# A change to a kernel

A Trainium2 kernel in raw Bass. Each change is traced through the code before it is run; then its result is given, and at the end why.

## The inputs

From the reference program:

~~~python
kernel_name = 'mk_conv_preact_d2_conv_nhwc64_81653b'
_drawn_inputs = setup_inputs
def setup_inputs(seed: int = 0):
    np.random.seed(seed)
    _w = jnp.asarray
    def _rec_inputs():
        import jax
        import jax.numpy as jnp
        _gk = jax.random.key(seed)
        x = -0.000125 + 0.9999 * jax.random.normal(jax.random.fold_in(_gk, 1), (8, 256, 256, 64), jnp.float32)
        return x
    x = _rec_inputs()
    def _L0_conv_setup():
        import jax, jax.numpy as jnp
        import numpy as np
        B, H, W, C = (8, 256, 256, 64)
        M1, M2 = (32, 32)
        SCALE = 1.0 / (C * C)
        def _compl_mul2d(inp, weights):
            return jnp.einsum('bxyi,ioxy->bxyo', inp, weights)
        key = jax.random.key(seed)
        ku, k1, k2, k3, k4 = jax.random.split(key, 5)
        u = jax.random.normal(ku, (B, H, W, C), dtype=jnp.float32)
        wshape = (C, C, M1, M2)
        w_pos_r = SCALE * jax.random.normal(k1, wshape, dtype=jnp.float32)
        w_pos_i = SCALE * jax.random.normal(k2, wshape, dtype=jnp.float32)
        w_neg_r = SCALE * jax.random.normal(k3, wshape, dtype=jnp.float32)
        w_neg_i = SCALE * jax.random.normal(k4, wshape, dtype=jnp.float32)
        return {'u': u, 'w_pos_r': w_pos_r, 'w_pos_i': w_pos_i, 'w_neg_r': w_neg_r, 'w_neg_i': w_neg_i}
    _L0_conv_all = _L0_conv_setup()
    _L0_conv_in = {k: v for k, v in _L0_conv_all.items() if k in ('w_pos_r', 'w_pos_i', 'w_neg_r', 'w_neg_i', )}
    del _L0_conv_all
    def _L1_conv_setup():
        import jax, jax.numpy as jnp
        import numpy as np
        from jax import lax
        N, H, W, C_IN = (16, 112, 112, 64)
        C_OUT, KSIZE, STRIDE, PAD = (64, 3, 1, 1)
        key = jax.random.key(seed)
        kx, kw = jax.random.split(key)
        x = jax.random.normal(kx, (N, H, W, C_IN), dtype=jnp.float32)
        fan_in = KSIZE * KSIZE * C_IN
        fan_out = KSIZE * KSIZE * C_OUT
        std = np.sqrt(2.0 / (fan_in + fan_out)).astype(np.float32)
        kernels = jax.random.normal(kw, (C_OUT, KSIZE, KSIZE, C_IN), dtype=jnp.float32) * std
        return {'x': x, 'kernels': kernels, 'mode': 0}
    _L1_conv_all = _L1_conv_setup()
    _L1_conv_in = {k: v for k, v in _L1_conv_all.items() if k in ('kernels', )}
    del _L1_conv_all
    return {
        "x": x,
        "L0_conv_w_pos_r": _L0_conv_in["w_pos_r"],
        "L0_conv_w_pos_i": _L0_conv_in["w_pos_i"],
        "L0_conv_w_neg_r": _L0_conv_in["w_neg_r"],
        "L0_conv_w_neg_i": _L0_conv_in["w_neg_i"],
        "L1_conv_kernels": _L1_conv_in["kernels"],
    }
def setup_inputs(seed=0):
    import zlib
    import numpy as np
    out = dict(_drawn_inputs(seed))
    spreads = {}
    factors = {'L0_conv_w_pos_r': 64.0,
     'L0_conv_w_pos_i': 64.0,
     'L0_conv_w_neg_r': 64.0,
     'L0_conv_w_neg_i': 64.0}
    for name, (base, spread) in spreads.items():
        noise = np.random.default_rng([zlib.crc32(name.encode()), seed]).standard_normal(out[name].shape)
        drawn = base * np.exp(spread * noise) if base else spread * noise
        out[name] = jnp.asarray(drawn.astype(out[name].dtype))
    for name, factor in factors.items():
        out[name] = (out[name] * factor).astype(out[name].dtype)
    return out
~~~

## The kernel

This version passes the check below. Parts that the changes do not touch are left out, as marked.

~~~python
import numpy as np
import concourse.bass as bass
from concourse import mybir
from contextlib import ExitStack
F32 = mybir.dt.float32
F32R = mybir.dt.float32r
F16 = mybir.dt.float16
ALU = mybir.AluOpType
ACT = mybir.ActivationFunctionType
AX = mybir.AxisListType
P = 128
B, H, W, C = 8, 256, 256, 64
NKX, NKY = 64, 32
# ... lines 14 to 17 left out
RC = 16
CPI = H // RC
NCH = B * CPI
GIVEN = 1
WSCALE = 8192.0
CW = {}
# ... lines 24 to 29 left out
def constants():
# ... lines 31 to 56 left out
    put("diag2", (k % C == np.arange(C)[None, :]))
# ... lines 58 to 61 left out
class Chain:
    def __init__(self, eng, sem, before, steps):
        self.eng, self.sem, self.before, self.steps, self.n = eng, sem, before, steps, 0
    def __call__(self, ins):
        self.n += 1
        ins.then_inc(self.sem, 1)
        self.eng.wait_ge(self.sem, self.before + self.n)
    def end(self):
        assert self.n == self.steps, self.n
def program(nc, x, w_pos_r, w_pos_i, w_neg_r, w_neg_i, ker, cst_in, out):
    modes_x = nc.dram_tensor("modes_x", [B, P, NKX * NKY], F32, kind="Internal").ap()
    modes_o = nc.dram_tensor("modes_o", [3, B, NKX, NKY * C], F32, kind="Internal").ap()
    with ExitStack() as ctx:
        sb = lambda name, shape, dt=F32: ctx.enter_context(nc.sbuf_tensor(name, shape, dt))
        sem = lambda name: ctx.enter_context(nc.semaphore(name))
        ps = ctx.enter_context(nc.psum_tensor("ps", [P, 8, 512], F32))
        cst = sb("cst", [P, NCONST])
        con = lambda name: cst[:, CW[name][0]:CW[name][1]]
# ... lines 80 to 86 stand in the diff
        fi_hi = sb("fi_hi", [P, W], F32R)
        fi_lo = sb("fi_lo", [P, W], F32R)
        setup(nc, cst_in, ker, ps, cst, con, ones, halves, taps, w_sq, fi_hi, fi_lo)
        phase_a(nc, x, modes_x, ps, con, cst_in[0:1, 0:8], ident, ones, mean0, dev0)
        phase_m(nc, (w_pos_r, w_pos_i), (w_neg_r, w_neg_i), modes_x, modes_o, ps, con, cst_in[0:1, 0:8], dev0)
        phase_b(nc, x, out, modes_x, modes_o, ps, con, cst_in[0:1, 0:8], ident, ones, halves, taps, w_sq, mean0, dev0, fi_hi, fi_lo)
def setup(nc, cst_in, ker, ps, cst, con, ones, halves, taps, w_sq, fi_hi, fi_lo):
    with ExitStack() as ctx:
# ... lines 95 to 100 stand in the diff
        block = ctx.enter_context(nc.Block())
        @block.sync
        def _(sync):
            sync.dma_start(cst[:, :], cst_in).then_inc(consts_in, 16)
            for r in range(2):
                sync.dma_start(kw[:, :, r, :], ker.rearrange("o y x i -> o (y x) i")).then_inc(kernels_in, 16)
        @block.tensor
        def _(pe):
            pe.wait_ge(consts_in, 16)
            pe.wait_ge(kernels_in, 32)
            ident64 = con("ident")[0:C, 0:C]
            for tap in range(9):
                last = nc.tensor.transpose(ps[:, tap // 8, (tap % 8) * C:(tap % 8 + 1) * C],
                                           kw[:, tap, :, :].rearrange("o r i -> o (r i)"), ident64)
            last.then_inc(turned, 1)
            pe.wait_ge(squared, 1)
            pe.wait_ge(filled, 2)
            nc.tensor.matmul(ps[:, 2, 0:1], halves[:, :], w_part[:, :], start=True, stop=True).then_inc(summed, 1)
        @block.vector
# ... lines 120 to 139 stand in the diff
            nc.vector.tensor_tensor(fi_lo[:, :], con("fi"), fi_hi[:, :].bitcast(F32), ALU.subtract)
            dve.wait_ge(summed, 1)
            nc.vector.tensor_copy(w_sq[:, :], ps[:, 2, 0:1])
def phase_a(nc, x, modes_x, ps, con, con_in, ident, ones, mean0, dev0):
    NX = 8
    CB = 4
    CG = 16
    KB = 8
    NTR, NHG, NKB = C // CB, C // CG, NKY // KB
    x_v = x.rearrange("b (n r) (p j) c -> (b n) p r (j c)", r=RC, j=2)
    with ExitStack() as ctx:
        sb = lambda name, shape, dt=F32: ctx.enter_context(nc.sbuf_tensor(name, shape, dt))
        sem = lambda name: ctx.enter_context(nc.semaphore(name))
        xt = sb("a_xt", [P, NX, RC, 2 * C])
        sq = sb("a_sq", [P, 2, RC * 2 * C])
        acc = sb("a_acc", [P, RC * 2 * C])
# ... lines 156 to 159 left out
        xh = sb("a_xh", [P, NKY, C])
        xc = sb("a_xc", [P, NKX, NKY])
        tmp = sb("a_tmp", [P, 8])
        seed = sb("a_seed", [1, 8])
        x_in = [sem(f"x_in{u}") for u in range(NX)]
        dft_done, dft_evac = sem("dft_done"), sem("dft_evac")
        sq_done, sq_used = sem("sq_done"), sem("sq_used")
        turned, gh_evac = sem("gw_turned"), sem("gh_evac")
        hdft_done, xh_evac = sem("hdft_done"), sem("xh_evac")
        mode_turned, xc_evac = sem("mode_turned"), sem("xc_evac")
        red_ready, sums_done, stats_step = sem("red_ready"), sem("sums_done"), sem("stats_step")
        xc_ready, xc_stored = sem("xc_ready"), sem("xc_stored")
        acc_summed, acc_cleared = sem("acc_summed"), sem("acc_cleared")
# ... lines 173 to 177 left out
        def _(sync):
            def load(n, u):
                for half in (slice(0, RC // 2), slice(RC // 2, RC)):
                    sync.dma_start(xt[:, u, half, :], x_v[n][:, half]).then_inc(x_in[u], 16)
# ... lines 182 to 189 left out
        def _(pe):
            with pe.Fori(0, B) as b:
                with pe.Fori(0, CPI // NX) as t:
                    for u in range(NX):
                        pe.wait_ge(x_in[u], (b * (CPI // NX) + t) * 32 + 32)
                        pe.wait_ge(dft_evac, b * CPI + t * NX + (u + 1))
# ... lines 196 to 201 left out
                pe.wait_ge(dft_evac, b * CPI + (CPI + 2))
# ... lines 203 to 230 left out
        def _(act):
            with act.Fori(0, B) as b:
                with act.Fori(0, CPI // NX) as t:
                    for u in range(NX):
                        act.wait_ge(x_in[u], (b * (CPI // NX) + t) * 32 + 32)
                        act.wait_ge(sq_used, b * CPI + t * NX + (u + 1))
                        nc.scalar.activation(sq[:, u % 2, :], xt[:, u, :, :].rearrange("p r e -> p (r e)"),
                                             ACT.Square).then_inc(sq_done, 1)
                act.wait_ge(hdft_done, b * NHG + GIVEN)
                for q in range(NTR):
                    act.wait_ge(turned, b * NTR + (q + 1) + GIVEN)
                    nc.scalar.activation(gh[:, CB * q:CB * (q + 1), :].rearrange("p c k -> p (c k)"),
                                         ps[:, 2 + q % 2, :], ACT.Copy).then_inc(gh_evac, 1)
                act.wait_ge(xc_stored, b * 16 + 16)
                for q in range(NKB):
                    act.wait_ge(mode_turned, b * NKB + (q + 1) + GIVEN)
                    bank = ps[:, 6 + q % 2, :].rearrange("p (y f k) -> p f k y", y=KB // 2, f=2)
# ... lines 248 to 253 left out
        def _(dve):
# ... lines 255 to 259 left out
            for i, s in enumerate((hdft_done, turned, sums_done, mode_turned)):
                nc.vector.memset(tmp[:, 4 + i:5 + i], 0.0).then_inc(s, GIVEN)
            nc.vector.memset(acc[:, :], 0.0).then_inc(acc_cleared, 1)
            with dve.Fori(0, B) as b:
                with dve.Fori(0, CPI // NX) as t:
                    for u in range(NX):
                        if u == 0:
                            dve.wait_ge(turned, b * NTR + GIVEN)
                            dve.wait_ge(acc_cleared, b + 1)
                        dve.wait_ge(dft_done, b * CPI + t * NX + (u + 1))
                        nc.vector.tensor_copy(gw[:, :, bass.ds(t * (8 * NX) + 8 * u, 8)],
                                              ps[:, u % 2, :].rearrange("p (r c) -> p c r", c=C)).then_inc(dft_evac, 1)
                        dve.wait_ge(sq_done, b * CPI + t * NX + (u + 1))
                        dve.wait_ge(sq_used, b * CPI + t * NX + (u + 2))
                        nc.vector.tensor_tensor(acc[:, :], acc[:, :], sq[:, u % 2, :], ALU.add).then_inc(sq_used, 1)
                dve.wait_ge(sq_used, b * CPI + (CPI + 2))
                dve.wait_ge(sums_done, b + GIVEN)
                nc.vector.tensor_reduce(red[:, :], acc[:, :].rearrange("p (m g e) -> p g m e", g=C // GRP, e=GRP),
                                        AX.XY, ALU.add).then_inc(acc_summed, 1)
# ... lines 279 to 283 left out
                dve.wait_ge(mode_turned, b * NKB + GIVEN)
                for q in range(NHG):
                    dve.wait_ge(hdft_done, b * NHG + (q + 1) + GIVEN)
                    nc.vector.tensor_copy(xh[:, :, CG * q:CG * (q + 1)],
                                          ps[:, 4 + q % 2, :].rearrange("p (c y) -> p y c", c=CG)).then_inc(xh_evac, 1)
                dve.wait_ge(sums_done, b + 1 + GIVEN)
# ... lines 290 to 299 left out
        def _(pool):
            pool.dma_start(seed[:, :], con_in).then_inc(xc_stored, 16)
# ... lines 302 to 304 left out
            pool.wait_ge(xc_stored, B * 16 + 16)
def phase_m(nc, w_pos, w_neg, modes_x, modes_o, ps, con, con_in, dev0):
    KC = 4
    NM = NKX // KC
    MC = KC * NKY
    TQ = 4
    KT = NKY // TQ
    with ExitStack() as ctx:
        sb = lambda name, shape, dt=F32: ctx.enter_context(nc.sbuf_tensor(name, shape, dt))
        sem = lambda name: ctx.enter_context(nc.semaphore(name))
# ... lines 315 to 318 left out
        seed = sb("m_seed", [1, 2, 8])
        rstd = sb("m_rstd", [P, 6, B])
        w_in = [sem(f"w_in{u}") for u in range(2)]
        xs_in = [sem(f"xs_in{u}") for u in range(2)]
        s_ready, o_done, o_evac, norm_step = sem("s_ready"), sem("o_done"), sem("o_evac"), sem("norm_step")
        var_ready, sqrt_done = sem("m_var_ready"), sem("m_sqrt_done")
        o_stored = [sem(f"o_stored{u}") for u in range(2)]
# ... lines 326 to 331 left out
        def _(sync):
# ... lines 333 to 338 left out
            with sync.Fori(0, HALF // 2 - 1) as t:
                for u in range(2):
                    sync.wait_ge(o_done, t * (2 * KC) + (KC * (u + 1) + KC) + GIVEN)
                    load(0, t * 2 + (u + 2), t * 2 + (u + 2), u)
            with sync.Fori(0, HALF // 2) as t:
                for u in range(2):
                    sync.wait_ge(o_done, t * (2 * KC) + (KC * (HALF + u - 1) + KC) + GIVEN)
# ... lines 346 to 361 left out
        def _(dve):
            nc.vector.memset(rstd[:, 5, 0:1], 0.0).then_inc(o_done, KC + GIVEN)
            nc.vector.memset(rstd[:, 5, 1:2], 0.0).then_inc(o_evac, 8)
# ... lines 365 to 368 left out
            nc.vector.memset(rstd[:, 5, 0:1], 0.0).then_inc(var_ready, 1)
# ... lines 370 to 378 left out
            with dve.Fori(0, NM // 2) as t:
                for u in range(2):
                    dve.wait_ge(xs_in[u], t * 16 + 16)
                    dve.wait_ge(o_done, t * (2 * KC) + KC * u + GIVEN)
                    cols = lambda q: st[:, u, :, q * B:(q + 1) * B].rearrange("p m b -> p b m")
                    scale = lambda row: rstd[:, row, :].unsqueeze(2).broadcast_to([P, B, MC])
                    nc.vector.tensor_tensor(cols(0), xs[:, u, :, :], scale(1), ALU.mult)
                    nc.vector.tensor_tensor(cols(2), xs[:, u, :, :], scale(2), ALU.mult)
                    nc.vector.tensor_tensor(cols(1)[C:P], xs[0:C, u, :, :], scale(0)[0:C], ALU.mult)
                    nc.vector.tensor_tensor(cols(1)[0:C], xs[C:P, u, :, :], scale(0)[C:P], ALU.mult).then_inc(s_ready, 1)
        @block.scalar
        def _(act):
            for u in range(2):
                act.dma_start(seed[:, u, :], con_in).then_inc(o_stored[u], 16)
            act.wait_ge(var_ready, 1)
            nc.scalar.activation(rstd[:, 4, :], rstd[:, 3, :], ACT.Sqrt).then_inc(sqrt_done, 1)
            with act.Fori(0, NM // 2) as t:
                for u in range(2):
                    act.wait_ge(o_stored[u], t * 64 + 16)
                    for k in range(KC):
                        act.wait_ge(o_done, t * (2 * KC) + (KC * u + k + 1 + KC) + GIVEN)
                        nc.scalar.activation(ot[:, u, k, :], ps[:, KC * u + k, :], ACT.Copy).then_inc(o_evac, 1)
                    act.wait_ge(o_evac, t * (2 * KC) + (KC * u + KC + 8))
                    for tq in range(TQ):
                        act.dma_start(o_v[t * 2 + u, tq], ot[32 * tq:32 * tq + 3 * B, u, :, :]).then_inc(o_stored[u], 16)
            for u in range(2):
                act.wait_ge(o_stored[u], NM // 2 * 64 + 16)
def phase_b(nc, x, out, modes_x, modes_o, ps, con, con_in, ident, ones, halves, taps, w_sq, mean0, dev0, fi_hi, fi_lo):
    RB = 8
# ... lines 408 to 416 stand in the diff
    x_v = x.rearrange("b (n r) (p j) c -> b n p j r c", r=RC, j=2)
    out_v = out.rearrange("b (n r) (p j) c -> b n p r (j c)", r=RB, j=2)
    with ExitStack() as ctx:
        sb = lambda name, shape, dt=F32: ctx.enter_context(nc.sbuf_tensor(name, shape, dt))
        sem = lambda name: ctx.enter_context(nc.semaphore(name))
# ... lines 422 to 444 stand in the diff
        part_ready, group_done, var_ready, sd_ready = map(sem, ("part_ready", "group_done", "b_var_ready", "sd_ready"))
# ... lines 446 to 457 stand in the diff
                for j in range(2):
                    sync.dma_start(xt[:, u, j, :, :], x_v[b, n][:, j]).then_inc(x_in[u], 16)
            def body(b, it, last=False):
                for kk in range(BB):
# ... lines 462 to 470 stand in the diff
                for form in range(2):
                    for ri in range(2):
                        sync.dma_start(om[NKX * ri:NKX * ri + NKX, form, :, :].rearrange("p y o -> p (y o)"),
                                       modes_o[form + ri, b]).then_inc(om_in, 16)
                sync.wait_ge(part_ready, b + GIVEN)
                sync.dma_start(xm[:, :, :].rearrange("p k y -> p (k y)"), modes_x[b]).then_inc(xm_in, 16)
                sync.wait_ge(y_done, b * NY + YG)
                for u in range(2):
                    load_x(b, u, u)
# ... lines 480 to 487 stand in the diff
                u = (n // 4) % 2
# ... lines 489 to 499 stand in the diff
                    for jj in range(2):
                        j = 1 - jj
                        nc.tensor.matmul(ps[:, bank, k * W + jj * P:k * W + (jj + 1) * P],
                                         xt[:, u, j, r:r + 2, :].rearrange("p r c -> p (r c)"), ident, is_transpose=True,
                                         start=(k == 0 and jj == 0), stop=False, skip_group_check=True)
                for k in range(2):
# ... lines 506 to 540 stand in the diff
                        if not (last and n >= 2 * BB):
                            y_bank(b, it, n)
# ... lines 543 to 556 stand in the diff
                pe.wait_ge(var_ready, b + 1)
                nc.tensor.matmul(ps[:, CV + 1, 0:1], halves[:, :], col["var"], start=True, stop=True).then_inc(sig_done, 1)
                pe.wait_ge(mean_ready, b + 1)
                nc.tensor.matmul(ps[:, CV + 2, 0:C], ones[:, :], diag[:, :], start=True, stop=True).then_inc(mrow_done, 1)
                pe.wait_ge(om_fixed, b + 1)
                for q in range(NTB):
# ... lines 563 to 565 left out
                    else:
                        pe.wait_ge(t_lo, b * NTB + (q - 3))
                    for i in range(2):
                        for half in range(2):
                            c = 2 * q + i + half * (C // 2)
                            last = nc.tensor.matmul(ps[64 * half:64 * half + 64, Y0 + q % 4, i * H:(i + 1) * H],
                                                    om[:, :, :, c].rearrange("p f y -> p (f y)"), con("eh"),
                                                    start=True, stop=True)
                    last.then_inc(t_done, 1)
                for n in range(3):
                    y_bank(b, 0, n)
                body(b, 0, first=True)
                with pe.Fori(1, NIT - 1) as it:
# ... lines 579 to 596 stand in the diff
                act.wait_ge(w_ready, b + GIVEN)
                for q in range(NOT):
                    act.wait_ge(oc_turned, b * NOT + (q + 1))
                    bank = ps[:, Y0 + q, :].rearrange("p (y f k) -> p f k y", y=4, f=2)
                    for f in range(2):
                        last = nc.scalar.activation(oc[C * f:C * f + C, :, 8 * q:8 * q + 8:2], bank[0:C, f, :, :], ACT.Copy)
                    last.then_inc(oc_even, 1)
                act.wait_ge(var_ready, b + 1)
# ... lines 605 to 611 stand in the diff
                        c = 2 * q + half * (C // 2)
                        last = nc.scalar.activation(
                            th[64 * half:64 * half + 64, :, c:c + 2],
                            ps[64 * half:64 * half + 64, Y0 + q % 4, :].rearrange("p (c h) -> p h c", c=2), ACT.Copy)
# ... lines 616 to 621 stand in the diff
                with act.Fori(1, NIT - 1) as it:
                    body(b, it)
                body(b, NIT - 1, last=True)
# ... lines 625 to 655 stand in the diff
                    bank = ps[:, Y0 + q, :].rearrange("p (y f k) -> p f k y", y=4, f=2)
                    for f in range(2):
                        last = v.tensor_copy(oc[C * f:C * f + C, :, 8 * q + 1:8 * q + 8:2], bank[C:P, f, :, :])
                    last.then_inc(oc_odd, 1)
                dve.wait_ge(oc_even, b * NOT + NOT)
                dve.wait_ge(oc_odd, b * NOT + NOT)
                dve.wait_ge(xm_in, b * 16 + 16)
                step = Chain(dve, bstep, b * STEPS, STEPS)
                rest = work[:, 0:NKX * (NKY - 1)].rearrange("p (k y) -> p k y", k=NKX)
                ky0 = work[:, 0:NKX]
                step(v.scalar_tensor_tensor(rest, xm[:, :, 1:], 2.0, oc[:, :, 1:], ALU.mult, ALU.add))
                step(v.scalar_tensor_tensor(rest, rest, 1.0, oc[:, :, 1:], ALU.mult, ALU.mult, accum_out=col["a_rest"]))
                step(v.scalar_tensor_tensor(ky0, xm[:, :, 0], 4.0, oc[:, :, 0], ALU.mult, ALU.add))
                step(v.scalar_tensor_tensor(ky0, ky0, 1.0, oc[:, :, 0], ALU.mult, ALU.mult, accum_out=col["a_ky0"]))
                step(v.scalar_tensor_tensor(work[:, 0:31], oc[:, 1:32, 0], 2.0, oc[:, 63:32:-1, 0],
                                            ALU.mult, ALU.mult, accum_out=col["a_mirror"]))
                step(v.tensor_tensor(col["a_dc"], oc[:, 0, 0:1], oc[:, 0, 0:1], ALU.mult))
                step(v.tensor_tensor(col["w1"], col["a_mirror"], col["a_dc"], ALU.add))
                step(v.tensor_tensor(col["w1"], col["w1"], con("sgnh"), ALU.mult))
                step(v.scalar_tensor_tensor(col["w2"], col["a_ky0"], 0.5, col["w1"], ALU.mult, ALU.add))
                step(v.scalar_tensor_tensor(col["part"], col["a_rest"], 2.0, col["w2"], ALU.mult, ALU.add))
                step(v.tensor_tensor(col["dc"], oc[:, 0, 0:1], xm[:, 0, 0:1], ALU.add))
                v.memset(sc[:, 23:24], 0.0).then_inc(part_ready, 1)
                dve.wait_ge(group_done, b + 1)
                step(v.tensor_scalar(col["mean_d"], ps[:, CV, 1:2], 1.0 / NORM, None, ALU.mult))
                step(v.tensor_tensor(col["mean"], col["mean_d"], mean0[:, bass.ds(b, 1)], ALU.add))
                step(v.scalar_tensor_tensor(col["w1"], ps[:, CV, 0:1], 1.0 / NPIX, dev0[:, bass.ds(b, 1)], ALU.mult, ALU.add))
                step(v.tensor_tensor(col["w2"], col["mean_d"], col["mean_d"], ALU.mult))
                step(v.scalar_tensor_tensor(col["w1"], col["w1"], 1.0 / NORM, col["w2"], ALU.mult, ALU.subtract))
                step(v.tensor_scalar(col["var"], col["w1"], 0.0, EPS, ALU.max, ALU.add))
                v.tensor_scalar(diag[:, :], con("diag_top"), col["mean"], None, ALU.mult).then_inc(mean_ready, 1)
                v.memset(sc[:, 23:24], 0.0).then_inc(var_ready, 1)
                dve.wait_ge(mrow_done, b + 1)
                step(v.tensor_copy(mrow[:, :], ps[:, CV + 2, 0:C]))
                step(v.scalar_tensor_tensor(om[0:1, 0, 0, :], mrow[0:1, :], float(-NPIX), om[0:1, 0, 0, :], ALU.mult, ALU.add))
                step(v.scalar_tensor_tensor(om[NKX:NKX + 1, 1, 0, :], mrow[NKX:NKX + 1, :], float(NPIX),
                                            om[NKX:NKX + 1, 1, 0, :], ALU.mult, ALU.add))
                v.memset(sc[:, 23:24], 0.0).then_inc(om_fixed, 1)
                dve.wait_ge(sig_done, b + 1)
                step(v.tensor_tensor(col["fro"], ps[:, CV + 1, 0:1], w_sq[:, :], ALU.add))
                v.memset(sc[:, 23:24], 0.0).then_inc(fro_ready, 1)
                dve.wait_ge(sd_ready, b + 1)
                step(v.reciprocal(col["w1"], col["sd"]))
                step(v.tensor_tensor(col["w1"], col["w1"], col["var"], ALU.mult))
                step(v.tensor_tensor(col["w1"], col["w1"], col["sd"], ALU.add))
                step(v.tensor_scalar(col["sigma"], col["w1"], 0.5, None, ALU.mult))
                step(v.reciprocal(col["rstd"], col["sigma"]))
                dve.wait_ge(froot_ready, b + 1)
# ... lines 704 to 719 stand in the diff
                for q in range(NTB):
                    dve.wait_ge(t_hi, b * NTB + (q + 1))
                    for half in range(2):
                        c = 2 * q + half * (C // 2)
                        mine, other = slice(64 * half, 64 * half + 64), slice(64 * (1 - half), 64 * (1 - half) + 64)
                        last = v.tensor_tensor(th[other, :, c:c + 2],
                                               ps[mine, Y0 + q % 4, :].rearrange("p (c h) -> p h c", c=2),
# ... lines 727 to 747 stand in the diff
    from concourse.bass_utils import run_bass_kernel_spmd
    nc = bacc.Bacc("TRN2", target_bir_lowering=False, num_devices=1)
    arrays, args = {}, []
    for name in _INS:
        arrays[name] = np.ascontiguousarray(inputs[name])
# ... lines 753 to 755 left out
    out = nc.dram_tensor("out", (B, H, W, C), F32, kind="ExternalOutput").ap()
# ... lines 757 to 759 left out
~~~

## The check

Each version is built for the chip and then run in the instruction-level simulator with its race detector on. The run must end, and the outputs must be finite and agree with the reference within bounds. A version can fail by a data race, a semaphore race, a deadlock, NaN or inf, wrong values, a read of memory that it has not written, or a refusal by the build. The simulator fills memory that was never written with NaN and refuses most reads of bytes that still belong to an earlier tile. The race detector takes semaphore waits and drains, with what follows from them, as order. Queue order serves between TensorE's matmuls and transposes, except in the row-tile case below; on another engine it does not order a compute instruction's write after an earlier compute instruction's read, whatever the distance. It also counts as data races, when nothing orders them, two engines on one PSUM bank and 32-partition quadrant, reads included; two matmuls from different row tiles of one tiling mode into one bank and quadrant; and two Pool instructions in which different Q7 cores both read or both write the same 16 partitions, the cores being counted from each operand's start partition. A wait on an engine's compute instruction covers its earlier compute instructions. Most reads of SBUF or PSUM bytes last written under another tensor's name are refused, padding included.

## Change 1, to the kernel above

~~~diff
--- before.py
+++ after.py
@@ -80,7 +80,7 @@
         ident = con("ident")
         ones = sb("ones", [P, P])
         halves = sb("halves", [P, P])
-        taps = sb("taps", [P, 3, 4, C])
+        taps = sb("taps", [P, 4, 4, C])
         w_sq = sb("w_sq", [P, 1])
         mean0 = sb("mean0", [P, B])
         dev0 = sb("dev0", [P, B])
@@ -95,6 +95,7 @@
         kw = ctx.enter_context(nc.sbuf_tensor("kw", [C, 9, 2, C], F32))
         w_part = ctx.enter_context(nc.sbuf_tensor("w_part", [P, 1], F32))
         w_junk = ctx.enter_context(nc.sbuf_tensor("w_junk", [P, 3 * 4 * C], F32))
+        raw = ctx.enter_context(nc.sbuf_tensor("raw_taps", [P, 3, 4 * C], F32))
         sem = lambda name: ctx.enter_context(nc.semaphore(name))
         consts_in, kernels_in, filled, turned, squared, summed, split = map(
             sem, ("consts_in", "kernels_in", "filled", "turned", "w_squared", "w_summed", "fi_split"))
@@ -120,20 +121,30 @@
         def _(dve):
             nc.vector.memset(ones[:, :], 1.0).then_inc(filled, 1)
             nc.vector.memset(halves[:, :], 0.5).then_inc(filled, 1)
-            nc.vector.memset(taps[:, :, :, :], 0.0).then_inc(filled, 1)
+            nc.vector.memset(raw[:, :, :], 0.0).then_inc(filled, 1)
             dve.wait_ge(filled, 3)
             dve.wait_ge(turned, 1)
             for dx in range(3):
                 for r in range(2):
                     for q in range(r, r + 3):
                         tap = (r + 2 - q) * 3 + dx
-                        last = nc.vector.tensor_copy(taps[C * r:C * r + C, dx, q, :],
+                        last = nc.vector.tensor_copy(raw[C * r:C * r + C, dx, C * q:C * q + C],
                                                      ps[C * r:C * r + C, tap // 8, (tap % 8) * C:(tap % 8 + 1) * C])
             last.then_inc(filled, 1)
             dve.wait_ge(filled, 4)
-            flat = taps[:, :, :, :].rearrange("p a b c -> p (a b c)")
+            flat = raw[:, :, :].rearrange("p a e -> p (a e)")
             nc.vector.scalar_tensor_tensor(w_junk[:, :], flat, 1.0, flat, ALU.mult, ALU.mult,
                                            accum_out=w_part[:, :]).then_inc(squared, 1)
+            part = lambda i: taps[:, i, :, :].rearrange("p q o -> p (q o)")
+            nc.vector.tensor_copy(part(0), raw[:, 0, :])
+            nc.vector.tensor_copy(part(1), raw[:, 2, :]).then_inc(squared, 1)
+            dve.wait_ge(squared, 2)
+            nc.vector.tensor_tensor(raw[:, 0, :], raw[:, 0, :], raw[:, 2, :], ALU.add).then_inc(filled, 1)
+            dve.wait_ge(filled, 5)
+            nc.vector.tensor_scalar(raw[:, 0, :], raw[:, 0, :], 0.5, None, ALU.mult).then_inc(filled, 1)
+            dve.wait_ge(filled, 6)
+            nc.vector.scalar_tensor_tensor(part(2), raw[:, 1, :], 0.5, raw[:, 0, :], ALU.mult, ALU.add)
+            nc.vector.scalar_tensor_tensor(part(3), raw[:, 1, :], 0.5, raw[:, 0, :], ALU.mult, ALU.subtract)
             dve.wait_ge(consts_in, 16)
             nc.vector.tensor_copy(fi_hi[:, :], con("fi")).then_inc(split, 1)
             dve.wait_ge(split, 1)
@@ -408,9 +419,13 @@
     NB = H // RB
     BB = 4
     NIT = NB // BB
+    OB = 2
     NY = H // 4
     RING = 16
-    ZW = W + 4
+    ZW = W + 2
+    PH = P
+    PARTS = (2, 3, 0, 1)
+    NP = len(PARTS)
     NOT = NKY // 8
     NTB = C // 4
     Y0, CV = 0, 4
@@ -422,23 +437,26 @@
         om = sb("b_om", [P, 2, NKY, C])
         xm = sb("b_xm", [P, NKX, NKY])
         oc = sb("b_oc", [P, NKX, NKY])
-        work = sb("b_work", [P, NKX * NKY])
-        sc = sb("b_sc", [P, 32])
+        sc = sb("b_sc", [P, 36])
         th = sb("b_th", [P, H, C], F32R)
-        ts = sb("b_ts", [P, 2, RC, C], F32R)
+        ts = sb("b_ts", [P, 4, RB, C], F32R)
+        yb = sb("b_yb", [P, 4, 2, ZW])
+        vb = sb("b_vb", [P, 4, 2, NP, PH])
+        work = vb[:, 0:2, :, :, :].rearrange("p s k v e -> p (s k v e)")
+        wf = vb[:, 2, :, :, :].rearrange("p k v e -> p (k v e)").rearrange("p (v q o) -> p v q o", v=NP, q=4)
         xt = sb("b_xt", [P, 2, 2, RC, C])
-        zh = sb("b_zh", [P, RING, ZW], F16)
-        zl = sb("b_zl", [P, RING, ZW], F16)
-        wf = sb("b_wf", [P, 3, 4, C])
-        wh = sb("b_wh", [P, 3, 4, C], F16)
-        wl = sb("b_wl", [P, 3, 4, C], F16)
+        zh = sb("b_zh", [P, RING, NP, PH], F16)
+        zl = sb("b_zl", [P, RING, NP, PH], F16)
+        wh = sb("b_wh", [P, NP, 4, C], F16)
+        wl = sb("b_wl", [P, NP, 4, C], F16)
+        ab = sb("b_ab", [P, RB * C])
         diag = sb("b_diag", [P, C])
-        seed = sb("b_seed", [1, BB, 8])
+        seed = sb("b_seed", [1, OB, 8])
         mrow = sb("b_mrow", [P, C])
-        ob = sb("b_ob", [P, BB, RB, 2 * C])
+        ob = sb("b_ob", [P, OB, RB, 2 * C])
         col = {n: sc[:, i:i + 1] for i, n in enumerate(
             ("a_rest", "a_ky0", "a_mirror", "a_dc", "part", "dc", "mean", "mean_d", "var", "sd", "sigma", "rstd",
-             "w1", "w2", "fro", "froot", "f", "inv_f", "sigma_f", "w3"))}
+             "w1", "w2", "fro", "froot", "f", "inv_f", "sigma_f", "neg_inv_f"))}
         om_in, xm_in = sem("om_in"), sem("xm_in")
         x_in = [sem(f"bx_in{u}") for u in range(2)]
         oc_turned, oc_even, oc_odd = sem("oc_turned"), sem("oc_even"), sem("oc_odd")
@@ -446,12 +464,14 @@
         sig_done, fro_ready, froot_ready = map(sem, ("sig_done", "fro_ready", "froot_ready"))
         w_ready, mean_ready, mrow_done, om_fixed = map(sem, ("w_ready", "mean_ready", "mrow_done", "om_fixed"))
         t_done, t_hi, t_lo, ts_ready = map(sem, ("t_done", "t_hi", "t_lo", "ts_ready"))
-        y_done, z_hi, z_lo, conv_done, out_evac = map(sem, ("y_done", "z_hi", "z_lo", "conv_done", "out_evac"))
-        out_stored = [sem(f"out_stored{u}") for u in range(BB)]
+        y_done, y_evac, v_sum, v_diff = map(sem, ("y_done", "y_evac", "v_sum", "v_diff"))
+        z_hi, z_lo, conv_done, out_evac = map(sem, ("z_hi", "z_lo", "conv_done", "out_evac"))
+        out_stored = [sem(f"out_stored{u}") for u in range(OB)]
         bstep, cleared = sem("bstep"), sem("cleared")
         block = ctx.enter_context(nc.Block())
         YG = 8
-        STEPS = 35
+        SLOT = 4
+        STEPS = 36
         @block.sync
         def _(sync):
             def load_x(b, n, u):
@@ -462,9 +482,9 @@
                     if kk % 2 == 0 and not last:
                         sync.wait_ge(y_done, b * NY + it * (2 * BB) + (2 * kk + 4 + YG))
                         load_x(b, it * 2 + (kk // 2 + 2), kk // 2)
-                    sync.wait_ge(out_evac, b * (2 * NB) + it * (2 * BB) + 2 * (kk + 1) + GIVEN)
-                    sync.dma_start(out_v[b, it * BB + kk], ob[:, kk, :, :]).then_inc(out_stored[kk], 16)
-            for u in range(BB):
+                    sync.wait_ge(out_evac, b * (NP * NB) + it * (NP * BB) + NP * (kk + 1) + NP)
+                    sync.dma_start(out_v[b, it * BB + kk], ob[:, kk % OB, :, :]).then_inc(out_stored[kk % OB], 16)
+            for u in range(OB):
                 sync.dma_start(seed[:, u, :], con_in).then_inc(out_stored[u], 16)
             with sync.Fori(0, B) as b:
                 sync.wait_ge(t_done, b * NTB + GIVEN)
@@ -480,8 +500,8 @@
                 with sync.Fori(0, NIT - 1) as it:
                     body(b, it)
                 body(b, NIT - 1, last=True)
-            for u in range(BB):
-                sync.wait_ge(out_stored[u], B * NIT * 16 + 16)
+            for u in range(OB):
+                sync.wait_ge(out_stored[u], B * (NB // OB) * 16 + 16)
         @block.tensor
         def _(pe):
             def y_bank(b, it, n):
@@ -489,11 +509,11 @@
                 if n % 4 == 0:
                     uses = b * (CPI // 2) + it + (n // 8)
                     pe.wait_ge(x_in[u], uses * 32 + 32)
-                    pe.wait_ge(ts_ready, b * CPI + it * 2 + (n // 4 + 1) + GIVEN)
+                pe.wait_ge(ts_ready, b * NB + it * BB + (n // 2 + 1) + GIVEN)
                 if isinstance(it, int) and 2 * BB * it + n < 4:
                     pe.wait_ge(t_lo, b * NTB + NTB)
                 else:
-                    pe.wait_ge(z_lo, b * NY + it * (2 * BB) + (n - 3) + GIVEN)
+                    pe.wait_ge(y_evac, b * NY + it * (2 * BB) + (n - 3) + GIVEN)
                 bank = Y0 + n % 4
                 for k in range(2):
                     r = (n % 4) * 4 + 2 * k
@@ -506,35 +526,30 @@
                     r = (n % 4) * 4 + 2 * k
                     for f in (fi_hi, fi_lo):
                         last = nc.tensor.matmul(ps[:, bank, k * W:(k + 1) * W],
-                                                ts[:, u, r:r + 2, :].rearrange("p r c -> p (r c)"), f[:, :],
+                                                ts[:, (n // 2) % 4, r % RB:r % RB + 2, :].rearrange("p r c -> p (r c)"), f[:, :],
                                                 start=False, stop=(f is fi_lo and k == 1), skip_group_check=True)
                 last.then_inc(y_done, 1)
             def conv_block(b, it, kk, first, last_block):
-                k_done = b * NB + it * BB + kk
-                pe.wait_ge(z_lo, b * NY + it * (2 * BB) + (2 * kk + (2 if last_block else 3)) + GIVEN)
+                done = b * (NP * NB) + it * (NP * BB) + NP * kk
+                pe.wait_ge(z_lo, b * NY + it * (2 * BB) + (2 * kk + (2 if last_block else 3)) + SLOT)
                 if first:
                     pe.wait_ge(w_ready, b + 1 + GIVEN)
-                if isinstance(it, int) and BB * it + kk < 2:
-                    pe.wait_ge(out_evac, b * (2 * NB) + GIVEN)
-                else:
-                    pe.wait_ge(out_evac, k_done * 2 - 2 + GIVEN)
                 pairs = range(4 * kk - (0 if first else 1), 4 * kk + (4 if last_block else 5))
-                for j in range(2):
-                    bank = CV + 2 * (kk % 2) + j
-                    n, total = 0, 9 * len(pairs)
-                    for dx in range(3):
-                        at = ((0, 1 + P, 1), (1 + P, 1, 2 + P))[j][dx]
-                        for z, w in ((zh, wh), (zl, wh), (zh, wl)):
-                            for pair in sorted(pairs, key=lambda q: not 4 * kk <= q < 4 * kk + 4):
-                                row = 2 * pair - 1 - RB * kk
-                                q0, q1 = max(0, -row), min(4, RB - row)
-                                last = nc.tensor.matmul(
-                                    ps[:, bank, (row + q0) * C:(row + q1) * C],
-                                    z[:, pair % RING, at:at + P],
-                                    w[:, dx, q0:q1, :].rearrange("p q o -> p (q o)"),
-                                    start=(n == 0), stop=(n == total - 1), skip_group_check=True)
-                                n += 1
-                last.then_inc(conv_done, 1)
+                pairs = sorted(pairs, key=lambda q: not 4 * kk <= q < 4 * kk + 4)
+                for i, part in enumerate(PARTS):
+                    pe.wait_ge(out_evac, done + i + 1)
+                    n, total = 0, 3 * len(pairs)
+                    for z, w in ((zh, wh), (zl, wh), (zh, wl)):
+                        for pair in pairs:
+                            row = 2 * pair - 1 - RB * kk
+                            q0, q1 = max(0, -row), min(4, RB - row)
+                            last = nc.tensor.matmul(
+                                ps[:, CV + i, (row + q0) * C:(row + q1) * C],
+                                z[:, pair % RING, part, :],
+                                w[:, part, q0:q1, :].rearrange("p q o -> p (q o)"),
+                                start=(n == 0), stop=(n == total - 1), skip_group_check=True)
+                            n += 1
+                    last.then_inc(conv_done, 1)
             def body(b, it, first=False, last=False):
                 for kk in range(BB):
                     for n in (2 * kk + 3, 2 * kk + 4):
@@ -543,14 +558,14 @@
                     conv_block(b, it, kk, first and kk == 0, last and kk == BB - 1)
             with pe.Fori(0, B) as b:
                 pe.wait_ge(om_in, b * 64 + 64)
-                pe.wait_ge(z_lo, b * NY + GIVEN)
+                pe.wait_ge(y_evac, b * NY + GIVEN)
                 for q in range(NOT):
                     for i in range(4):
                         ky = 8 * q + 2 * i
                         last = nc.tensor.transpose(ps[:, Y0 + q, i * P:(i + 1) * P],
                                                    om[:, 0, ky:ky + 2, :].rearrange("p y c -> p (y c)"), ident)
                     last.then_inc(oc_turned, 1)
-                pe.wait_ge(out_evac, b * (2 * NB) + GIVEN)
+                pe.wait_ge(out_evac, b * (NP * NB) + NP)
                 pe.wait_ge(part_ready, b + 1 + GIVEN)
                 nc.tensor.matmul(ps[:, CV, 0:1], con("pair_all"), col["part"], start=True, stop=True)
                 nc.tensor.matmul(ps[:, CV, 1:2], con("pair_re"), col["dc"], start=True, stop=True).then_inc(group_done, 1)
@@ -579,18 +594,34 @@
                     body(b, it)
                 body(b, NIT - 1, last=True)
         def z_slot(t, n):
-            return t[:, (2 * n) % RING:(2 * n) % RING + 2, 1:1 + W]
+            return t[:, (2 * n) % RING:(2 * n) % RING + 2, :, :].rearrange("p k v e -> p (k v e)")
+        def v_slot(n):
+            return vb[:, n % 4, :, :, :].rearrange("p k v e -> p (k v e)")
         def y_order(nit_last):
             return [[n for n in (2 * kk + 3, 2 * kk + 4) if not (nit_last and n >= 2 * BB)] for kk in range(BB)]
         @block.scalar
         def _(act):
+            def rows(b, it, m):
+                act.wait_ge(y_done, b * NY + it * (2 * BB) + (2 * m + 2))
+                nc.scalar.activation(ts[:, m % 4, :, :], th[:, bass.ds(it * (BB * RB) + m * RB, RB), :].bitcast(F32), ACT.Copy)\
+                    .then_inc(ts_ready, 1)
+            def take_y(b, it, n):
+                act.wait_ge(y_done, b * NY + it * (2 * BB) + (n + 1 + YG))
+                for s in (v_sum, v_diff):
+                    act.wait_ge(s, b * NY + it * (2 * BB) + (n + 1))
+                nc.scalar.activation(yb[:, n % 4, :, 1:1 + W], ps[:, Y0 + n % 4, :].rearrange("p (k w) -> p k w", k=2),
+                                     ACT.Copy, scale=col["rstd"]).then_inc(y_evac, 1)
             def high(b, it, n, blocks):
-                act.wait_ge(y_done, b * NY + it * (2 * BB) + (n + 1 + YG))
-                act.wait_ge(conv_done, blocks + GIVEN)
-                nc.scalar.activation(z_slot(zh, n), ps[:, Y0 + n % 4, :].rearrange("p (k w) -> p k w", k=2),
-                                     ACT.Copy, scale=col["rstd"]).then_inc(z_hi, 1)
+                for s in (v_sum, v_diff):
+                    act.wait_ge(s, b * NY + it * (2 * BB) + (n + 1 + SLOT))
+                act.wait_ge(conv_done, blocks * NP + GIVEN)
+                nc.scalar.activation(z_slot(zh, n), v_slot(n), ACT.Copy).then_inc(z_hi, 1)
             def body(b, it, first=False, last=False):
                 for kk, banks in enumerate(y_order(last)):
+                    if not (last and kk + 3 >= BB):
+                        rows(b, it, kk + 3)
+                    for n in banks:
+                        take_y(b, it, n)
                     for n in banks:
                         high(b, it, n, b * NB if first and kk == 0 else b * NB + it * BB + (kk - 1))
             with act.Fori(0, B) as b:
@@ -605,7 +636,7 @@
                 nc.scalar.activation(col["sd"], col["var"], ACT.Sqrt).then_inc(sd_ready, 1)
                 act.wait_ge(fro_ready, b + 1)
                 nc.scalar.activation(col["froot"], col["fro"], ACT.Sqrt).then_inc(froot_ready, 1)
-                act.wait_ge(ts_ready, b * CPI + GIVEN)
+                act.wait_ge(ts_ready, b * NB + GIVEN)
                 for q in range(NTB):
                     act.wait_ge(t_done, b * NTB + (q + 1) + GIVEN)
                     for half in range(2):
@@ -616,6 +647,11 @@
                     last.then_inc(t_hi, 1)
                 act.wait_ge(w_ready, b + 1 + GIVEN)
                 act.wait_ge(cleared, 1)
+                act.wait_ge(t_lo, b * NTB + NTB)
+                for m in range(3):
+                    rows(b, 0, m)
+                for n in range(3):
+                    take_y(b, 0, n)
                 for n in range(3):
                     high(b, 0, n, b * NB)
                 body(b, 0, first=True)
@@ -625,31 +661,53 @@
         @block.vector
         def _(dve):
             v = nc.vector
+            def sums(b, it, n):
+                dve.wait_ge(y_evac, b * NY + it * (2 * BB) + (n + 1 + GIVEN))
+                dve.wait_ge(z_lo, b * NY + it * (2 * BB) + (n + 1))
+                even, odd = yb[:, n % 4, :, 1 + PH:1 + W], yb[:, n % 4, :, 1:1 + PH]
+                v.tensor_tensor(vb[:, n % 4, :, 2, :], even, odd, ALU.add)
+                v.tensor_tensor(vb[:, n % 4, :, 3, :], even, odd, ALU.subtract).then_inc(v_sum, 1)
             def low(b, it, n):
                 dve.wait_ge(z_hi, b * NY + it * (2 * BB) + (n + 1))
-                v.scalar_tensor_tensor(z_slot(zl, n), ps[:, Y0 + n % 4, :].rearrange("p (k w) -> p k w", k=2),
-                                       col["rstd"], z_slot(zh, n), ALU.mult, ALU.subtract).then_inc(z_lo, 1)
-            def take(b, it, kk):
-                dve.wait_ge(conv_done, b * NB + it * BB + (kk + 1) + GIVEN)
-                dve.wait_ge(out_stored[kk], (b * NIT + it) * 16 + 16)
-                for j in range(2):
-                    v.scalar_tensor_tensor(ob[:, kk, :, C * j:C * j + C],
-                                           ps[:, CV + 2 * (kk % 2) + j, :].rearrange("p (r o) -> p r o", o=C),
-                                           col["inv_f"], mrow[:, :].unsqueeze(1).broadcast_to([P, RB, C]),
+                v.tensor_tensor(z_slot(zl, n), v_slot(n), z_slot(zh, n), ALU.subtract).then_inc(z_lo, 1)
+            def take(b, it, kk, i):
+                done = b * (NP * NB) + it * (NP * BB) + NP * kk
+                dve.wait_ge(conv_done, done + (i + 1) + GIVEN)
+                bank = ps[:, CV + i, :].rearrange("p (r o) -> p r o", o=C)
+                m1 = ab[:, :].rearrange("p (r o) -> p r o", o=C)
+                even, odd = ob[:, kk % OB, :, 0:C], ob[:, kk % OB, :, C:2 * C]
+                if i == 0:
+                    v.scalar_tensor_tensor(m1, bank, col["inv_f"], mrow[:, :].unsqueeze(1).broadcast_to([P, RB, C]),
                                            ALU.mult, ALU.add).then_inc(out_evac, 1)
+                elif i == 1:
+                    dve.wait_ge(out_stored[kk % OB], (b * (NB // OB) + it * (BB // OB) + kk // OB) * 16 + 16)
+                    dve.wait_ge(out_evac, done + NP + 1)
+                    v.scalar_tensor_tensor(even, bank, col["inv_f"], m1, ALU.mult, ALU.add)
+                    v.scalar_tensor_tensor(odd, bank, col["neg_inv_f"], m1, ALU.mult, ALU.add).then_inc(out_evac, 1)
+                else:
+                    dve.wait_ge(out_evac, done + NP + 2)
+                    side, scale = ((even, col["inv_f"]), (odd, col["neg_inv_f"]))[i - 2]
+                    v.scalar_tensor_tensor(side, bank, scale, side, ALU.mult, ALU.add).then_inc(out_evac, 1)
             def body(b, it, first=False, last=False):
                 for kk, banks in enumerate(y_order(last)):
+                    if not (first and kk == 0):
+                        take(b, it - 1 if kk == 0 else it, (kk - 1) % BB, 3)
                     for n in banks:
+                        sums(b, it, n)
+                    take(b, it, kk, 0)
+                    for n in banks[:1]:
                         low(b, it, n)
-                    if not (first and kk == 0):
-                        take(b, it - 1 if kk == 0 else it, (kk - 1) % BB)
+                    take(b, it, kk, 1)
+                    for n in banks[1:]:
+                        low(b, it, n)
+                    take(b, it, kk, 2)
             v.memset(sc[:, 23:24], 0.0).then_inc(y_done, YG)
-            for i, s in enumerate((t_done, part_ready, z_lo, out_evac, w_ready, ts_ready, conv_done)):
-                v.memset(sc[:, 24 + i:25 + i], 0.0).then_inc(s, GIVEN)
-            for z in (zh, zl):
-                v.memset(z[:, :, 0:1], 0.0)
-                v.memset(z[:, :, 1 + W:], 0.0)
-            v.memset(sc[:, 22:23], 0.0).then_inc(cleared, 1)
+            for i, (s, given) in enumerate(((t_done, GIVEN), (part_ready, GIVEN), (w_ready, GIVEN), (ts_ready, GIVEN),
+                                            (conv_done, GIVEN), (y_evac, GIVEN), (out_evac, NP),
+                                            (z_lo, SLOT), (v_sum, SLOT), (v_diff, SLOT))):
+                v.memset(sc[:, 24 + i:25 + i], 0.0).then_inc(s, given)
+            v.memset(yb[:, :, :, 0:1], 0.0)
+            v.memset(yb[:, :, :, 1 + W:], 0.0).then_inc(cleared, 1)
             with dve.Fori(0, B) as b:
                 for q in range(NOT):
                     dve.wait_ge(oc_turned, b * NOT + (q + 1))
@@ -704,16 +762,18 @@
                 step(v.reciprocal(col["w2"], col["froot"]))
                 step(v.tensor_scalar(col["f"], col["w2"], WSCALE, None, ALU.mult))
                 step(v.reciprocal(col["inv_f"], col["f"]))
-                step(v.tensor_tensor(col["sigma_f"], col["sigma"], col["f"], ALU.mult))
-                step(v.tensor_scalar(wf[:, :, :, :].rearrange("p a q o -> p (a q o)"),
+                step(v.tensor_scalar(col["neg_inv_f"], col["inv_f"], -1.0, None, ALU.mult))
+                step(v.scalar_tensor_tensor(col["sigma_f"], col["sigma"], 0.5, col["f"], ALU.mult, ALU.mult))
+                step(v.tensor_scalar(wf.rearrange("p a q o -> p (a q o)"),
                                      taps[:, :, :, :].rearrange("p a q o -> p (a q o)"), col["f"], None, ALU.mult))
                 for r in range(2):
                     half = slice(C * r, C * r + C)
-                    step(v.scalar_tensor_tensor(wf[half, 1, 1 + r, :], con("diag2")[half], col["sigma_f"][half],
-                                                wf[half, 1, 1 + r, :], ALU.mult, ALU.add))
-                dve.wait_ge(conv_done, b * NB + GIVEN)
+                    step(v.scalar_tensor_tensor(wf[half, 2:4, 1 + r, :],
+                                                con("diag2")[half].unsqueeze(1).broadcast_to([C, 2, C]), col["sigma_f"][half],
+                                                wf[half, 2:4, 1 + r, :], ALU.mult, ALU.add))
+                dve.wait_ge(conv_done, b * (NP * NB) + GIVEN)
                 step(v.tensor_copy(wh[:, :, :, :].rearrange("p a q o -> p (a q o)"),
-                                   wf[:, :, :, :].rearrange("p a q o -> p (a q o)")))
+                                   wf.rearrange("p a q o -> p (a q o)")))
                 step(v.tensor_tensor(wl[:, :, :, :], wf[:, :, :, :], wh[:, :, :, :], ALU.subtract))
                 step.end()
                 v.memset(sc[:, 23:24], 0.0).then_inc(w_ready, 1)
@@ -727,21 +787,30 @@
                                                th[mine, :, c:c + 2].bitcast(F32), ALU.subtract)
                     last.then_inc(t_lo, 1)
                 for n in range(3):
+                    sums(b, 0, n)
+                for n in range(3):
                     low(b, 0, n)
                 body(b, 0, first=True)
                 with dve.Fori(1, NIT - 1) as it:
                     body(b, it)
                 body(b, NIT - 1, last=True)
-                take(b, NIT - 1, BB - 1)
+                take(b, NIT - 1, BB - 1, 3)
         @block.gpsimd
         def _(pool):
+            def diffs(b, it, n):
+                pool.wait_ge(y_evac, b * NY + it * (2 * BB) + (n + 1 + GIVEN))
+                pool.wait_ge(z_lo, b * NY + it * (2 * BB) + (n + 1))
+                cols = yb[:, n % 4, :, :].rearrange("p k (g e) -> p k g e", g=2)
+                nc.gpsimd.tensor_tensor(vb[:, n % 4, :, 0:2, :], cols[:, :, :, 0:PH], cols[:, :, :, 1:1 + PH], ALU.subtract)\
+                    .then_inc(v_diff, 1)
             with pool.Fori(0, B) as b:
-                with pool.Fori(0, CPI // 2) as t:
-                    for u in range(2):
-                        pool.wait_ge(t_lo, b * NTB + NTB)
-                        pool.wait_ge(y_done, b * NY + t * 8 + (4 * u + 4))
-                        nc.gpsimd.tensor_copy(ts[:, u, :, :], th[:, bass.ds(t * (2 * RC) + RC * u, RC), :].bitcast(F32))\
-                            .then_inc(ts_ready, 1)
+                for n in range(3):
+                    diffs(b, 0, n)
+                with pool.Fori(0, NIT - 1) as it:
+                    for n in range(3, 3 + 2 * BB):
+                        diffs(b, it, n)
+                for n in range(3, 2 * BB):
+                    diffs(b, NIT - 1, n)
 _INS = ["x", "L0_conv_w_pos_r", "L0_conv_w_pos_i", "L0_conv_w_neg_r", "L0_conv_w_neg_i", "L1_conv_kernels"]
 def kernel(**inputs):
     import concourse.bacc as bacc
~~~

### Trace

1. Hunks in order.
 - `taps` goes to [P,4,4,C].
 - Setup gains `raw_taps`, second and later `squared`/`filled` increments, and four `part(i)` writes.
 - Constants: OB=2, PH=128, NP=4, PARTS=(2,3,0,1).
 - Phase B buffers: `ts` has 4 slots of 8 rows; `yb`, `vb` and `ab` are new; `work` and `wf` become views of `vb`; `zh`/`zl` are [16,4,128]; `ob` has 2 slots.
 - Semaphores `y_evac`, `v_sum`, `v_diff` are new; SLOT=4, STEPS=36.
 - Sync: `out_evac` and `out_stored` counts.
 - PE: `y_bank` waits, and a conv over banks 4 to 7.
 - ACT: `rows`, `take_y`, `high`.
 - DVE: `sums`, `low`, `take` in four parts, the givens, and the weight steps.
 - Pool: `diffs` replaces the `ts` copies.

2. Setup. Is `raw[:,0]` overwritten while still read? The square and the copy to `part(0)` read it; the second copy reads `raw[:, 2, :]`. `.then_inc(squared, 1)` on the second copy brings the count to 2, `dve.wait_ge(squared, 2)` follows, and that covers the earlier DVE instructions. The in-place add brings `filled` to 5 (awaited), the halving to 6 (awaited), then parts 2 and 3 read. PE's `squared>=1` is met first by the square itself, which wrote `w_part`. Ordered.

3. Algebra. The first half of a row is odd columns (jj=0 takes j=1), the second half even. With d0=odd(p-1), d1=even(p), d2=odd(p), d3=even(p+1):
 - `cols` splits 258 columns into two groups of 129. Group 0 gives yb[p]-yb[p+1]=d0-d2; group 1 gives yb[129+p]-yb[130+p]=d1-d3.
 - Parts 2 and 3 are d1+d2 and d1-d2.
 - Weights are g0, g2, (g0+g1+g2)/2 and (g1-g0-g2)/2.
 - Even output = part2+part3+part0; this equals g0·d0+g1·d1+g2·d2. Odd output = part2-part3-part1 = g0·d1+g1·d2+g2·d3.
 
 `take` has bank 4 as part 2, bank 5 as part 3 (+ into even, - into odd), bank 6 as part 0 into even, and bank 7 as part 1 with `neg_inv_f` into odd. The identity term enters g1, so 0.5·sigma·f goes into parts 2 and 3: `wf[half, 2:4, 1 + r, :]`. `mrow` is added once through `m1` and reaches both sides. Values agree.

4. View sizes. `work` is 2·2·4·128=2048=64·32. `wf` is 1024=4·4·64. Both carry the name `b_vb`, so no read crosses a name. `sc` memsets use columns 23 to 33 of 36. The Pool operand has free dims [2,2,128], in SBUF throughout, starting at partition 0, hence no PSUM and no core mismatch. STEPS: only the `neg_inv_f` step is added, 35+1=36.

5. Space, bytes per partition, phase B: om 16384, xm 8192, oc 8192, sc 144, th 65536, ts 8192, yb 8256, vb 16384, xt 16384, zh 16384, zl 16384, wh 2048, wl 2048, ab 2048, diag 256, seed 64, mrow 256, ob 8192 = 195344. Outer buffers without `cst`: 512+512+4096+4+32+32+1024+1024=7236. Total 202580. The Trainium skill gives about 208 KiB usable, leaving about 10,200 for `cst`, or about 2,550 columns. NCONST is in lines left out. The named constants visible (ident, fi, eh, two pair matrices, diag2, diag_top, sgnh) come to about 1000 columns. No printed line shows an overflow.

6. `ts` ring. `rows(m)` waits `y_done >= 2m+2` with YG=8, so bank 2m-7, the last reader of slot (m-4)%4, is done. m=0 needs 2 of 8; m=6 at it=1 needs 22, meaning 14 banks. `y_bank` waits `n//2+1+GIVEN`: n=10 needs six row groups. Rows per batch: 3+7·4+1=32=NB, so `act.wait_ge(ts_ready, b * NB + GIVEN)` guards `th` before its rewrite. The last `rows(b,7,3)` reads rows 248 to 255, in bounds. `act.wait_ge(t_lo, ...)` precedes the first row read.

7. `yb` and PSUM Y ring. `take_y(n)` waits `v_sum` and `v_diff` at n+1 with 4 given, so both readers of n-4 are done. PE waits `y_evac` n-3+1, so evacuation n-4 is done; for n<4 it waits `t_lo`. Only ACT reads the Y results in these banks now. Pads: the second memset increments `cleared`, ACT waits it, and Pool gets it through `y_evac`.

8. `vb` ring. `sums` and `diffs` wait `z_lo >= n+1` with 4 given, so low(n-4) is done, and high(n-4) before it by `z_hi`. Does `low` read DVE's own sums unordered? It waits `z_hi`; ACT's `high` waited `v_sum` and `v_diff` at n+5. Closed. Does `work` in the next batch overwrite unread `vb`? The last `take` waits `conv_done`, whose block waited `z_lo` for n=7 of it=7; that covers every high and low. Pool's first diff of the batch waits `y_evac`, behind ACT's `w_ready`, so `work`/`wf` use is over.

9. `zh`/`zl` ring. high(2kk+4) writes pairs 4kk+8 and 4kk+9, over 4kk-8 and 4kk-7, last read by block kk-2. It waits kk-1 blocks times NP. At kk=3, it=2: (11-1)·4+1, blocks 0 to 9 done, block index 9=11-2. Exact.

10. Conv and output. PE part i waits `out_evac >= done+i+1`: with 4 given this is take(kk-1,i). Batch statistics on banks 4 to 6 wait `b*128+4`, and the first block waits `w_ready`. `ab`: is it rewritten under take(kk-1,1)'s reads? take(kk-1,2) waited `done+NP+2`, that very completion. In-place takes 2 and 3 wait the same mark. `ob` slot: `(b*16+it*2+kk//2)*16+16` counts the seed and previous stores; final 8·16·16+16. The store waits all four parts. Scale columns for the next batch are rewritten after `group_done`, behind PE's `out_evac` wait.

11. Progress in trip kk. PE issues banks 2kk+3 and 2kk+4, then block kk, which needs low(2kk+2), done last trip. DVE does take(kk-1,3), sums, take 0, low(2kk+3), take 1, low(2kk+4), take 2. ACT needs sums and only blocks through kk-2. Sync's load waits bank 2kk+3, issued before block kk; take(kk,1) needs the store of kk-2, whose part 3 fell in trip kk-1. No cycle. Pool: 3+7·8+5=64=NY.

12. Givens from one engine, increments from another: could `y_evac>=2` or `v_diff` be met by a mix? take_y(0) first waits `v_diff>=1`, which only the DVE given can supply, and the DVE gave `y_evac` earlier; Pool's first increment follows take_y(0). Ordered.

13. Forecast. The riskiest new access is the aliasing of `work`/`wf` onto `vb` between Pool, ACT and DVE, closed by the final `conv_done` wait and by `w_ready` before `y_evac`. The remaining doubt is the unprinted size of `cst`. No fault was found in the printed lines, so a pass is expected.

Verdict before the run: it passes the check (chance of passing: 85 in 100).

### Result

The version passed the check.

## Why change 1 passed

A near version failed with a data race:

~~~text
RaceCondition: Single-core race (core 0)
WRITE(raw_taps) without proper synchronization with prior op READ(raw_taps) which is DVE instruction #22, but this WRITE is only synchronized with DVE instructions through #21.
[cut]
~~~

From that version to this one:

~~~diff
--- before.py
+++ after.py
@@ -138,5 +138,6 @@
             part = lambda i: taps[:, i, :, :].rearrange("p q o -> p (q o)")
             nc.vector.tensor_copy(part(0), raw[:, 0, :])
-            nc.vector.tensor_copy(part(1), raw[:, 2, :])
+            nc.vector.tensor_copy(part(1), raw[:, 2, :]).then_inc(squared, 1)
+            dve.wait_ge(squared, 2)
             nc.vector.tensor_tensor(raw[:, 0, :], raw[:, 0, :], raw[:, 2, :], ALU.add).then_inc(filled, 1)
             dve.wait_ge(filled, 5)
~~~

The new setup code reads `raw` three times: the square, with `flat` as both inputs, and the copies to `part(0)` and `part(1)`. It then overwrites `raw[:, 0, :]` in place with the add.

The near version had no DVE wait between those reads and the add. The square increments `squared`, but only PE waited on it. The last DVE wait was `dve.wait_ge(filled, 4)`, which covers the three memsets and the 18 tap copies.

The message says that the write is ordered only through DVE instruction #21, while the read is #22. Counting 3 + 18 = 21 puts the square at #22. That instruction is likely, since the message names no line. The copy to `part(0)` reads the same bytes with as little cover.

Here `.then_inc(squared, 1)` on the second copy and `dve.wait_ge(squared, 2)` close the gap. The count of 2 needs that copy, and a wait on an engine's compute instruction covers its earlier compute instructions, so all three reads are finished.

The deciding rule is the check's statement that queue order on an engine other than TensorE does not order a compute instruction's write after an earlier compute instruction's read. The message applies it. The later rewrite and the reads for parts 2 and 3 are held by `filled` at 5 and 6.

On a chip. No chip run of this version is shown, and a pass in the simulator leaves that open.

The trace in hindsight. The forecast was right. Step 2 decided it: it asked whether `raw[:,0]` is overwritten while read, and closed that with `dve.wait_ge(squared, 2)`, exactly the line missing from the near version. The recount agrees: 202580 bytes without `cst`, 32 row groups and 64 diffs per batch, and conv blocks 0 to 9 complete before the ring write at `it=2`, `kk=3`.

Step 5's "about 1000 columns" was an estimate resting on left-out lines. The pass settles that `cst` fits. It also shows that the aliasing of `work` and `wf` onto `vb`, named as the riskiest access in step 13, raises no race in the checker.

To carry over. When a change adds an in-place update on VectorE to a buffer that earlier VectorE instructions only read, look for a DVE wait on the last of those reads. A semaphore that only another engine waits on does not by itself order the write.
